# A change to a kernel

A Trainium2 kernel in Tile for eight cores. Each change is traced through the code before it is run; then its result is given, and at the end why.

## The kernel

This version passes the check below.

~~~python
import concourse.bass as bass
from concourse import mybir
BF = mybir.dt.bfloat16
F32 = mybir.dt.float32
ACT = mybir.ActivationFunctionType
ALU = mybir.AluOpType
AX = mybir.AxisListType
NEG = -1.0e30
EPS = 1e-5
def input_shard_spec():
    return {"x": (("core_a", "core_b", "hbm"), None, None, None)}
def kernel(tc, ins, outs):
    nc = tc.nc
    x = ins["x"]
    out = outs[0]
    with (
        tc.sbuf_pool(name="sb", bufs=1) as sb,
        tc.psum_pool(name="ps", bufs=1) as ps,
    ):
        def S(name, shape, dt=BF):
            return sb.tile(shape, dt, name=name)
        def P(name, shape, bank, dt=F32):
            return ps.tile(shape, dt, name=name, offset=bank * 2048)
        w_sb = S("w_sb", [128, 1024])
        x_sb = S("x_sb", [128, 12, 96])
        ident = S("ident", [128, 128])
        cmat = S("cmat", [128, 129])
        onesm = S("onesm", [128, 128])
        ones1 = S("ones1", [128, 128])
        maskc = S("maskc", [128, 4, 36])
        masks = S("masks", [128, 4, 36])
        maska = S("maska", [128, 36])
        a_bd = S("a_bd", [128, 8, 128])
        b1t = S("b1t", [128, 128])
        b2t = S("b2t", [128, 128])
        two72 = S("two72", [128, 72])
        sel = S("sel", [128, 32, 144])
        zero1 = S("zero1", [128, 128])
        nc.vector.memset(w_sb[:, 768:1024], 0.0)
        nc.vector.memset(x_sb[:], 1.0)
        nc.gpsimd.memset(zero1[:], 0.0)
        nc.vector.memset(ones1[:], 1.0)
        nc.vector.memset(onesm[:], 1.0 / 128)
        nc.vector.memset(two72[:], 2.0)
        nc.gpsimd.affine_select(
            out=ident[:], in_=ones1[:], pattern=[[-1, 128]], compare_op=ALU.is_equal,
            fill=0.0, base=0, channel_multiplier=1,
        )
        nc.sync.dma_start(out=w_sb[:, 0:768], in_=ins["L0_tok_w"][:, :])
        nc.scalar.dma_start(out=w_sb[:, 768:769], in_=ins["L0_tok_b"][:].unsqueeze(1))
        xv = x[:, :, :, :].rearrange("b c (hp ph) w -> c b ph hp w", ph=16)
        for c in range(3):
            for b in range(2):
                e = [nc.scalar, nc.gpsimd, nc.sync][c]
                e.dma_start(out=x_sb[32 * c:32 * c + 32:2, 6 * b:6 * b + 6, :], in_=xv[c, b])
                e.dma_start(
                    out=x_sb[32 * c + 1:32 * c + 32:2, 6 * b:6 * b + 6, 0:88],
                    in_=xv[c, b, :, :, 8:96],
                )
        wts = {}
        for i, nme in enumerate(["q_u", "k_u", "q_c", "v_u", "k_c", "v_c"]):
            wts[nme] = S("w" + nme, [128, 512])
            e = [nc.sync, nc.gpsimd][i % 2]
            e.dma_start(out=wts[nme][:], in_=ins["L0_attn_w_" + nme][:, :])
        wo = S("wo", [128, 4, 128])
        nc.sync.dma_start(out=wo[:], in_=ins["L0_attn_w_out"][:, :].rearrange("(c p) e -> p c e", p=128))
        wg = S("wg", [128, 8])
        nc.gpsimd.dma_start(out=wg[:], in_=ins["L0_ffn_Wg"][:, :])
        nc.gpsimd.memset(b1t[:], 0.0)
        nc.gpsimd.memset(b2t[:], 0.0)
        nc.gpsimd.dma_start(out=b1t[0:32, :], in_=ins["L0_ffn_b1"][:, :].rearrange("e (fb f) -> (e fb) f", f=128))
        nc.gpsimd.dma_start(out=b2t[0:8, :], in_=ins["L0_ffn_b2"][:, :])
        w1 = S("w1", [128, 8, 512])
        w2 = S("w2", [128, 32, 128])
        w1v = ins["L0_ffn_W1"][:, :, :].rearrange("e d f -> d e f")
        w2v = ins["L0_ffn_W2"][:, :, :].rearrange("e (fb f) d -> f (e fb) d", f=128)
        for hlf in range(2):
            nc.sync.dma_start(out=w1[:, 4 * hlf:4 * hlf + 4, :], in_=w1v[:, 4 * hlf:4 * hlf + 4, :])
        for hlf in range(2):
            nc.sync.dma_start(out=w2[:, 16 * hlf:16 * hlf + 16, :], in_=w2v[:, 16 * hlf:16 * hlf + 16, :])
        nc.vector.tensor_scalar(cmat[:, 0:128], ident[:], 1.0 / 128, None, ALU.subtract)
        nc.vector.memset(cmat[:, 128:129], 1.0 / 128)
        for im in range(2):
            sl = slice(64 * im, 64 * im + 64)
            nc.gpsimd.affine_select(
                out=masks[sl], in_=zero1[sl, 0:1].unsqueeze(1).broadcast_to([64, 4, 36]),
                pattern=[[0, 4], [-1, 36]], compare_op=ALU.is_gt, fill=NEG, base=0, channel_multiplier=1,
            )
            nc.gpsimd.affine_select(
                out=maska[sl], in_=ones1[sl, 0:36], pattern=[[1, 36]], compare_op=ALU.is_ge,
                fill=0.0, base=0, channel_multiplier=-1,
            )
            nc.gpsimd.affine_select(
                out=maskc[sl], in_=zero1[sl, 0:1].unsqueeze(1).broadcast_to([64, 4, 36]),
                pattern=[[0, 4], [-1, 36]], compare_op=ALU.is_ge, fill=NEG, base=0, channel_multiplier=1,
            )
        nc.gpsimd.memset(a_bd[:], 0.0)
        nc.gpsimd.tensor_copy(sel[:], ident[:, 0:32].unsqueeze(2).broadcast_to([128, 32, 144]))
        wT = S("wT", [128, 8, 129])
        wview = w_sb[:, :].rearrange("e (m q) -> e q m", q=8)
        for g, (q0, n) in enumerate([(0, 3), (3, 3), (6, 2)]):
            pw = P(f"pwT{g}", [128, 3, 129], g)
            for j in range(n):
                nc.tensor.matmul(pw[:, j, :], wview[:, q0 + j], cmat[:], start=True, stop=True)
            if g == 1:
                nc.scalar.copy(wT[:, q0:q0 + n, :], pw[:, 0:n, :])
            else:
                nc.vector.tensor_copy(wT[:, q0:q0 + n, :], pw[:, 0:n, :])
        xq = x_sb[:, :, :].rearrange("p bh (wp q) -> p q (bh wp)", q=16)
        hT = P("hT", [128, 72], 3)
        for q in range(8):
            nc.tensor.matmul(hT[:], wT[:, q, 0:128], xq[:, q], start=(q == 0), stop=(q == 7))
        sq = S("sq", [128, 72])
        nc.scalar.activation(sq[:], hT[:], ACT.Square)
        varp = P("varp", [128, 72], 4)
        nc.tensor.matmul(varp[:], onesm[:], sq[:], start=True, stop=True)
        std = S("std", [128, 72], F32)
        epst = S("epst", [128, 1], F32)
        nc.vector.memset(epst[:], EPS)
        nc.scalar.activation(std[:], varp[:], ACT.Sqrt, bias=epst[:])
        rst = S("rst", [128, 72], F32)
        nc.vector.reciprocal(rst[:], std[:])
        hn = S("hn", [128, 72])
        nc.vector.tensor_tensor(hn[:], hT[:], rst[:], ALU.mult)
        hc = S("hc", [128, 72])
        nc.vector.tensor_copy(hc[:], hT[:])
        acc = P("acc", [72, 129], 7)
        for q in range(8):
            nc.tensor.matmul(acc[:], xq[:, q], wT[:, q, :], start=(q == 0), stop=False)
        nc.tensor.matmul(acc[:, 0:128], two72[:], b2t[:], start=False, stop=False)
        qk = {}
        for nme, bank in [("q_u", 0), ("k_u", 1), ("q_c", 2), ("v_u", 5), ("k_c", 6)]:
            pt = P("p" + nme, [128, 4, 72], bank)
            for blk in range(4):
                nc.tensor.matmul(pt[:, blk, :], wts[nme][:, 128 * blk:128 * blk + 128], hn[:], start=True, stop=True)
            t = S("s" + nme, [128, 4, 72])
            if nme in ("q_u", "v_u"):
                nc.scalar.copy(t[:], pt[:])
            else:
                nc.vector.tensor_copy(t[:], pt[:])
            qk[nme] = t
        def scores(name, bank0, lname, rname, mask):
            p = P(name, [128, 2, 512], bank0)
            for hp in range(2):
                if mask is not None:
                    nc.tensor.matmul(p[:, hp, 0:144], ident[:], mask[:], start=True, stop=False, skip_group_check=True)
            for hp in range(2):
                for hh in range(4):
                    for im in range(2):
                        nc.tensor.matmul(
                            p[64 * im:64 * im + 36, hp, 36 * hh:36 * hh + 36],
                            qk[lname][64 * hp:64 * hp + 64, hh, 36 * im:36 * im + 36],
                            qk[rname][64 * hp:64 * hp + 64, hh, 36 * im:36 * im + 36],
                            start=(mask is None), stop=True, skip_group_check=True,
                        )
            return p
        sg = scores("sg", 3, "k_u", "q_u", masks)
        th = S("th", [128, 2, 144], F32)
        nc.scalar.activation(th[:], sg[:, :, 0:144], ACT.Tanh, scale=1.0 / 16)
        t1 = S("t1", [128, 2, 4, 36])
        nc.vector.tensor_scalar(t1[:].rearrange("p a b c -> p a (b c)"), th[:], 1.0, None, ALU.add)
        ap_ = scores("ap", 0, "v_u", "q_c", None)
        abv = a_bd[:].rearrange("p (hp hh) i -> p hp hh i", hp=2)
        for im in range(2):
            sl = slice(64 * im, 64 * im + 36)
            nc.vector.tensor_tensor(
                abv[sl, :, :, 64 * im:64 * im + 36],
                ap_[sl, :, 0:144].rearrange("p a (b c) -> p a b c", b=4),
                maska[sl].unsqueeze(1).unsqueeze(1).broadcast_to([36, 2, 4, 36]),
                ALU.mult,
            )
        su = P("su", [128, 2, 4, 36], 6)
        for hp in range(2):
            for hh in range(4):
                nc.tensor.matmul(su[:, hp, hh, :], abv[:, hp, hh, :], t1[:, hp, hh, :], start=True, stop=True)
        scp = []
        for hp, bank in ((0, 2), (1, 5)):
            p = P(f"sc{hp}", [128, 144], bank)
            nc.tensor.matmul(p[:], ident[:], maskc[:], start=True, stop=False, skip_group_check=True)
            for hh in range(4):
                for im in range(2):
                    nc.tensor.matmul(
                        p[64 * im:64 * im + 36, 36 * hh:36 * hh + 36],
                        qk["q_c"][64 * hp:64 * hp + 64, hh, 36 * im:36 * im + 36],
                        qk["k_c"][64 * hp:64 * hp + 64, hh, 36 * im:36 * im + 36],
                        start=False, stop=True, skip_group_check=True,
                    )
            scp.append(p)
        t2 = S("t2", [128, 288], F32)
        suf = su[:].rearrange("p a b c -> p (a b c)")
        nc.scalar.activation(t2[:], suf, ACT.Tanh, scale=1.0 / 32)
        u = S("u", [128, 288], F32)
        nc.vector.scalar_tensor_tensor(u[:], t2[:], 1.0, suf, ALU.add, ALU.mult)
        z = S("z", [128, 288], F32)
        for hp in range(2):
            nc.vector.scalar_tensor_tensor(
                z[:, 144 * hp:144 * hp + 144], u[:, 144 * hp:144 * hp + 144], -0.25, scp[hp][:], ALU.mult, ALU.add
            )
        m = S("m", [128, 8], F32)
        zv = z[:].rearrange("p (h k) -> p h k", k=36)
        nc.vector.tensor_reduce(m[:], zv, AX.X, ALU.max)
        d = S("d", [128, 8, 36], F32)
        nc.vector.tensor_tensor(d[:], zv, m[:].unsqueeze(2).broadcast_to([128, 8, 36]), ALU.subtract)
        pe = S("pe", [128, 8, 36])
        nc.scalar.activation(pe[:], d[:], ACT.Exp, scale=0.125)
        vps = P("vps", [128, 2, 512], 0)
        vs = S("vs", [36, 2, 512])
        for im in range(2):
            nc.tensor.matmul(vps[0:36, im, :], hn[:, 36 * im:36 * im + 36], wts["v_c"][:], start=True, stop=True)
            nc.scalar.copy(vs[:, im, :], vps[0:36, im, :])
        ptp = P("ptp", [36, 8, 128], 3, BF)
        for h in range(8):
            nc.tensor.transpose(ptp[:, h, :], pe[:, h, :], ident[:])
        pT = S("pT", [36, 8, 72])
        ptv = ptp[:].rearrange("p h (im t) -> p h im t", im=2)[:, :, :, 0:36]
        pTv = pT[:].rearrange("p h (im t) -> p h im t", im=2)
        nc.vector.tensor_copy(pTv[:, 0:4], ptv[:, 0:4])
        nc.scalar.copy(pTv[:, 4:8], ptv[:, 4:8])
        den = P("den", [128, 288], 4)
        op = P("op", [128, 4, 72], 6)
        for hp in range(2):
            nc.tensor.matmul(
                den[64 * hp:64 * hp + 64, :], ones1[0:36, 0:64],
                pT[:, 4 * hp:4 * hp + 4, :].rearrange("p a b -> p (a b)"), start=True, stop=True,
            )
            for hh in range(4):
                for im in range(2):
                    h = 2 * hh + hp
                    nc.tensor.matmul(
                        op[64 * hp:64 * hp + 64, hh, 36 * im:36 * im + 36],
                        vs[:, im, 64 * h:64 * h + 64],
                        pT[:, 4 * hp + hh, 36 * im:36 * im + 36],
                        start=True, stop=True,
                    )
        rden = S("rden", [128, 288], F32)
        nc.vector.reciprocal(rden[:], den[:])
        oT = S("oT", [128, 4, 72])
        nc.vector.tensor_tensor(oT[:].rearrange("p a b -> p (a b)"), op[:].rearrange("p a b -> p (a b)"), rden[:], ALU.mult)
        wom = S("wom", [128, 4], F32)
        nc.vector.tensor_reduce(wom[:], wo[:], AX.X, ALU.add)
        wom2 = S("wom2", [128, 4], F32)
        nc.vector.tensor_scalar(wom2[:], wom[:], 1.0 / 128, None, ALU.mult)
        woc = S("woc", [128, 4, 128])
        nc.vector.tensor_tensor(woc[:], wo[:], wom2[:].unsqueeze(2).broadcast_to([128, 4, 128]), ALU.subtract)
        h2T = P("h2T", [128, 72], 5)
        nc.tensor.matmul(h2T[:], ident[:], hc[:], start=True, stop=False)
        for c in range(4):
            nc.tensor.matmul(h2T[:], woc[:, c, :], oT[:, c, :], start=False, stop=(c == 3))
        h2 = P("h2", [72, 128], 6)
        nc.tensor.matmul(h2[:], hc[:], ident[:], start=True, stop=False)
        for c in range(4):
            nc.tensor.matmul(h2[:], oT[:, c, :], woc[:, c, :], start=False, stop=(c == 3))
        for c in range(4):
            nc.tensor.matmul(acc[:, 0:128], oT[:, c, :], wo[:, c, :], start=False, stop=False)
        h2Ts = S("h2Ts", [128, 72])
        nc.vector.tensor_copy(h2Ts[:], h2T[:])
        lg = P("lg", [72, 8], 3)
        nc.tensor.matmul(lg[:], h2Ts[:], wg[:], start=True, stop=True)
        sq2 = S("sq2", [72, 128])
        ss = S("ss", [72, 1], F32)
        nc.scalar.activation(sq2[:], h2[:], ACT.Square, scale=128 ** -0.5, accum_out=ss[:])
        vare = S("vare", [72, 1], F32)
        mhalf = S("mhalf", [72, 1], F32)
        nc.vector.memset(mhalf[:], -0.5)
        nc.gpsimd.tensor_scalar(vare[:], ss[:], EPS, 1.0, ALU.add, ALU.mult)
        rs2 = S("rs2", [72, 1], F32)
        nc.gpsimd.tensor_tensor(rs2[:], vare[:], mhalf[:], ALU.pow)
        mx8 = S("mx8", [72, 8], F32)
        nc.vector.max(mx8[:], lg[:])
        dl = S("dl", [72, 1], F32)
        nc.vector.tensor_tensor(dl[:], mx8[:, 0:1], mx8[:, 1:2], ALU.subtract)
        dlr = S("dlr", [72, 1], F32)
        nc.vector.scalar_tensor_tensor(dlr[:], dl[:], 0.5, rs2[:], ALU.mult, ALU.mult)
        tr = S("tr", [72, 1], F32)
        nc.scalar.activation(tr[:], dlr[:], ACT.Tanh)
        hr = S("hr", [72, 1], F32)
        nc.vector.tensor_scalar(hr[:], rs2[:], 0.5, None, ALU.mult)
        p12 = S("p12", [72, 2], F32)
        nc.vector.scalar_tensor_tensor(p12[:, 0:1], tr[:], 1.0, hr[:], ALU.add, ALU.mult)
        nc.vector.tensor_tensor(p12[:, 1:2], rs2[:], p12[:, 0:1], ALU.subtract)
        h2s = S("h2s", [72, 128])
        nc.vector.tensor_copy(h2s[:], h2[:])
        dg = S("dg", [72, 2, 72])
        for i in range(2):
            nc.vector.tensor_scalar(dg[:, i, :], ident[0:72, 0:72], p12[:, i:i + 1], None, ALU.mult)
        xTp = P("xTp", [128, 144], 4)
        nc.tensor.matmul(xTp[:], h2s[:], dg[:].rearrange("p a b -> p (a b)"), start=True, stop=True)
        xT = S("xT", [128, 144])
        nc.vector.tensor_copy(xT[:], xTp[:])
        groups = [(0, 6), (2, 6), (5, 6), (0, 6), (2, 6), (4, 2)]
        b0 = 0
        for gi, (bank, n) in enumerate(groups):
            nb = (n + 2) // 3
            fp = P(f"f{gi}", [128, nb, 512], bank)
            per = n // nb
            for k in range(nb):
                nc.tensor.matmul(
                    fp[:, k, 0:144 * per], b1t[:],
                    sel[:, b0 + k * per:b0 + k * per + per, :].rearrange("p a b -> p (a b)"),
                    start=True, stop=False, skip_group_check=True,
                )
            for j in range(n):
                blk = b0 + j
                nc.tensor.matmul(
                    fp[:, j // per, 144 * (j % per):144 * (j % per) + 144],
                    w1[:, blk // 4, 128 * (blk % 4):128 * (blk % 4) + 128], xT[:],
                    start=False, stop=True, skip_group_check=True,
                )
            g = S(f"g{gi}", [128, n, 144])
            nc.scalar.activation(
                g[:].rearrange("p (a b) c -> p a (b c)", a=nb), fp[:, :, 0:144 * per], ACT.Gelu
            )
            gs = S(f"gs{gi}", [128, n, 72])
            nc.vector.tensor_tensor(gs[:], g[:, :, 0:72], g[:, :, 72:144], ALU.add)
            for j in range(n):
                blk = b0 + j
                nc.tensor.matmul(acc[:, 0:128], gs[:, j, :], w2[:, blk, :], start=False, stop=(blk == 31))
            b0 += n
        ob = S("ob", [72, 128])
        mcol = S("mcol", [72, 1], F32)
        nc.vector.tensor_copy(mcol[:], acc[:, 128:129])
        nc.vector.tensor_scalar(ob[:], acc[:, 0:128], mcol[:], None, ALU.add)
        every = S("every", [72, 8, 128])
        with tc.collective(replica_groups=[list(range(8))], shared_outs=[every[:]], sems=1) as cc:
            (recv,) = cc.sems
            inc = cc.remote_dma_broadcast_einops(every[:], ob[:], remote_sem=recv, repeat="R p f -> S p R f")
            cc.wait_inc(recv, inc, acquire=[every[:]])
        nc.sync.dma_start(
            out=out[:, :, :].flatten().rearrange("(r p f) -> p r f", r=8, p=72), in_=every[:]
        )
~~~

## The check

Each version is built for the chip and then run in the instruction-level simulator with its race detector on. The run must end, and the outputs must be finite and agree with the reference within bounds. A version can fail by a data race, a semaphore race, a deadlock, NaN or inf, wrong values, a read of memory that it has not written, or a refusal by the build. The simulator fills memory that was never written with NaN and refuses most reads of bytes that still belong to an earlier tile. Tile gives a tile its slot at its first write; tiles of one tag take their slots in the order in which the code first writes them, while other ready work may be reordered; a deadlock over slots is found when the kernel is built.

## Change 1, to the kernel above

~~~diff
--- before.py
+++ after.py
@@ -2,6 +2,7 @@
 from concourse import mybir
 BF = mybir.dt.bfloat16
 F32 = mybir.dt.float32
+U32 = mybir.dt.uint32
 ACT = mybir.ActivationFunctionType
 ALU = mybir.AluOpType
 AX = mybir.AxisListType
@@ -11,320 +12,355 @@
     return {"x": (("core_a", "core_b", "hbm"), None, None, None)}
 def kernel(tc, ins, outs):
     nc = tc.nc
-    x = ins["x"]
-    out = outs[0]
     with (
         tc.sbuf_pool(name="sb", bufs=1) as sb,
         tc.psum_pool(name="ps", bufs=1) as ps,
+        tc.manual_schedule(),
     ):
-        def S(name, shape, dt=BF):
-            return sb.tile(shape, dt, name=name)
-        def P(name, shape, bank, dt=F32):
-            return ps.tile(shape, dt, name=name, offset=bank * 2048)
-        w_sb = S("w_sb", [128, 1024])
-        x_sb = S("x_sb", [128, 12, 96])
-        ident = S("ident", [128, 128])
-        cmat = S("cmat", [128, 129])
-        onesm = S("onesm", [128, 128])
-        ones1 = S("ones1", [128, 128])
-        maskc = S("maskc", [128, 4, 36])
-        masks = S("masks", [128, 4, 36])
-        maska = S("maska", [128, 36])
-        a_bd = S("a_bd", [128, 8, 128])
-        b1t = S("b1t", [128, 128])
-        b2t = S("b2t", [128, 128])
-        two72 = S("two72", [128, 72])
-        sel = S("sel", [128, 32, 144])
-        zero1 = S("zero1", [128, 128])
-        nc.vector.memset(w_sb[:, 768:1024], 0.0)
-        nc.vector.memset(x_sb[:], 1.0)
-        nc.gpsimd.memset(zero1[:], 0.0)
-        nc.vector.memset(ones1[:], 1.0)
-        nc.vector.memset(onesm[:], 1.0 / 128)
-        nc.vector.memset(two72[:], 2.0)
-        nc.gpsimd.affine_select(
-            out=ident[:], in_=ones1[:], pattern=[[-1, 128]], compare_op=ALU.is_equal,
-            fill=0.0, base=0, channel_multiplier=1,
+        _body(tc, nc, ins, outs, sb, ps)
+def _body(tc, nc, ins, outs, sb, ps):
+    x = ins["x"]
+    out = outs[0]
+    PE, DVE, AC, PL, SP = nc.tensor, nc.vector, nc.scalar, nc.gpsimd, nc.sync
+    def S(name, shape, dt=BF):
+        return sb.tile(shape, dt, name=name)
+    def P(name, shape, bank, dt=F32):
+        return ps.tile(shape, dt, name=name, offset=bank * 2048)
+    def mm(o, l, r, start, stop):
+        PE.matmul(o, l, r, start=start, stop=stop, skip_group_check=True)
+    w_sb = S("w_sb", [128, 776])
+    x_sb = S("x_sb", [128, 12, 96])
+    SP.dma_start(out=w_sb[:, 0:768], in_=ins["L0_tok_w"][:, :])
+    raw = x[:, :, :, :]
+    for c in range(3):
+        e = [AC, SP, AC][c]
+        src = bass.AP(tensor=raw.tensor, offset=raw.offset + 9216 * c,
+                      ap=[[96, 16], [8, 2], [27648, 2], [1536, 6], [1, 88]])
+        dst = x_sb[32 * c:32 * c + 32, :, 0:88].rearrange("(ph hf) (b hp) w -> ph hf b hp w", hf=2, b=2)
+        e.dma_start(out=dst, in_=src)
+    AC.preload_act_table_set("natural_log_exp_and_others")
+    wts = {}
+    for nme in ["k_u", "q_u", "v_u", "q_c", "k_c", "v_c"]:
+        wts[nme] = S("w" + nme, [128, 512])
+        SP.dma_start(out=wts[nme][:], in_=ins["L0_attn_w_" + nme][:, :])
+    wo = S("wo", [128, 4, 128])
+    SP.dma_start(out=wo[:], in_=ins["L0_attn_w_out"][:, :].rearrange("(c p) e -> p c e", p=128))
+    w1 = S("w1", [128, 8, 512])
+    w2 = S("w2", [128, 32, 128])
+    w1v = ins["L0_ffn_W1"][:, :, :].rearrange("e d f -> d e f")
+    w2v = ins["L0_ffn_W2"][:, :, :].rearrange("e (fb f) d -> f (e fb) d", f=128)
+    for hlf in range(2):
+        SP.dma_start(out=w1[:, 4 * hlf:4 * hlf + 4, :], in_=w1v[:, 4 * hlf:4 * hlf + 4, :])
+    for hlf in range(2):
+        SP.dma_start(out=w2[:, 16 * hlf:16 * hlf + 16, :], in_=w2v[:, 16 * hlf:16 * hlf + 16, :])
+    ident = S("ident", [128, 128])
+    cmat = S("cmat", [128, 129])
+    onesm = S("onesm", [128, 128])
+    ones1 = S("ones1", [128, 128])
+    zero1 = S("zero1", [128, 1])
+    maskc = S("maskc", [128, 4, 36])
+    masks = S("masks", [128, 4, 36])
+    maska = S("maska", [128, 36])
+    maskr = S("maskr", [128, 36])
+    a_bd = S("a_bd", [128, 8, 128])
+    p_bd = S("p_bd", [128, 8, 72])
+    vT = S("vT", [128, 4, 2, 64])
+    sq = S("sq", [128, 2, 64])
+    b1t = S("b1t", [128, 128])
+    b2t = S("b2t", [128, 128])
+    two72 = S("two72", [128, 72])
+    sel = S("sel", [128, 32, 144])
+    epst = S("epst", [128, 1], F32)
+    wg = S("wg", [128, 8])
+    DVE.memset(ones1[:], 1.0)
+    DVE.memset(zero1[:], 0.0)
+    DVE.memset(w_sb[:, 768:776], 0.0)
+    DVE.memset(cmat[:, 128:129], 1.0 / 128)
+    DVE.memset(epst[:], EPS)
+    DVE.memset(x_sb[96:128].rearrange("p a b -> p (a b)").bitcast(U32), 0x3F803F80)
+    DVE.memset(onesm[:], 1.0 / 128)
+    DVE.memset(sq[:], 0.0)
+    PL.affine_select(
+        out=ident[:], in_=ones1[:], pattern=[[-1, 128]], compare_op=ALU.is_equal,
+        fill=0.0, base=0, channel_multiplier=1,
+    )
+    PL.dma_start(out=w_sb[:, 768:769], in_=ins["L0_tok_b"][:].unsqueeze(1))
+    DVE.tensor_scalar(cmat[:, 0:128], ident[:], 1.0 / 128, None, ALU.subtract)
+    DVE.memset(a_bd[:], 0.0)
+    DVE.memset(p_bd[:], 0.0)
+    DVE.memset(vT[:], 0.0)
+    for im in range(2):
+        sl = slice(64 * im, 64 * im + 64)
+        PL.affine_select(
+            out=masks[sl], in_=zero1[sl].unsqueeze(1).broadcast_to([64, 4, 36]),
+            pattern=[[0, 4], [-1, 36]], compare_op=ALU.is_gt, fill=NEG, base=0, channel_multiplier=1,
         )
-        nc.sync.dma_start(out=w_sb[:, 0:768], in_=ins["L0_tok_w"][:, :])
-        nc.scalar.dma_start(out=w_sb[:, 768:769], in_=ins["L0_tok_b"][:].unsqueeze(1))
-        xv = x[:, :, :, :].rearrange("b c (hp ph) w -> c b ph hp w", ph=16)
-        for c in range(3):
-            for b in range(2):
-                e = [nc.scalar, nc.gpsimd, nc.sync][c]
-                e.dma_start(out=x_sb[32 * c:32 * c + 32:2, 6 * b:6 * b + 6, :], in_=xv[c, b])
-                e.dma_start(
-                    out=x_sb[32 * c + 1:32 * c + 32:2, 6 * b:6 * b + 6, 0:88],
-                    in_=xv[c, b, :, :, 8:96],
+    for im in range(2):
+        sl = slice(64 * im, 64 * im + 64)
+        PL.affine_select(
+            out=maska[sl], in_=ones1[sl, 0:36], pattern=[[1, 36]], compare_op=ALU.is_ge,
+            fill=0.0, base=0, channel_multiplier=-1,
+        )
+    for im in range(2):
+        sl = slice(64 * im, 64 * im + 64)
+        PL.affine_select(
+            out=maskc[sl], in_=zero1[sl].unsqueeze(1).broadcast_to([64, 4, 36]),
+            pattern=[[0, 4], [-1, 36]], compare_op=ALU.is_ge, fill=NEG, base=0, channel_multiplier=1,
+        )
+    PL.memset(b1t[:], 0.0)
+    PL.memset(b2t[:], 0.0)
+    PL.memset(two72[:], 2.0)
+    PL.dma_start(out=wg[:], in_=ins["L0_ffn_Wg"][:, :])
+    PL.dma_start(out=b1t[0:32, :], in_=ins["L0_ffn_b1"][:, :].rearrange("e (fb f) -> (e fb) f", f=128))
+    PL.dma_start(out=b2t[0:8, :], in_=ins["L0_ffn_b2"][:, :])
+    wT = S("wT", [128, 8, 129])
+    wview = w_sb[:, :].rearrange("e (m q) -> e q m", q=8)
+    pws = []
+    for g, qs in enumerate([(1, 2, 3), (4, 5, 6), (7, 0)]):
+        pw = P(f"pwT{g}", [128, 3, 129], g)
+        for j, q in enumerate(qs):
+            mm(pw[0:97, j, :], wview[:, q], cmat[:], True, True)
+        pws.append(pw)
+    DVE.tensor_copy(wT[0:97, 1:4, :], pws[0][0:97])
+    AC.copy(wT[0:97, 4:7, :], pws[1][0:97])
+    DVE.tensor_copy(wT[0:97, 7, :], pws[2][0:97, 0])
+    DVE.tensor_copy(wT[0:97, 0, :], pws[2][0:97, 1])
+    xq = x_sb[:, :, :].rearrange("p bh (wp q) -> p q (bh wp)", q=16)
+    hT = P("hT", [128, 72], 3)
+    qord = [1, 2, 3, 4, 5, 6, 7, 0]
+    for i, q in enumerate(qord):
+        mm(hT[:], wT[0:97, q, 0:128], xq[0:97, q], i == 0, i == 7)
+    hc = S("hc", [128, 72])
+    DVE.tensor_copy(hc[:], hT[:])
+    sqv = sq[:, :, 0:36]
+    AC.activation(sqv, hT[:].rearrange("p (a b) -> p a b", a=2), ACT.Square)
+    acc = P("acc", [72, 129], 7)
+    for i in range(4):
+        mm(acc[:], xq[0:97, qord[i]], wT[0:97, qord[i], :], i == 0, False)
+    pj = {}
+    def proj(nme, bank):
+        pt = P("p" + nme, [128, 4, 72], bank)
+        for blk in range(4):
+            mm(pt[:, blk, :], wts[nme][:, 128 * blk:128 * blk + 128], hc[:], True, True)
+        pj[nme] = pt
+    varp = P("varp", [128, 73], 4)
+    mm(varp[:, 0:72], onesm[:], sqv, True, True)
+    mm(varp[:, 72:73], sq[:].rearrange("p a b -> p (a b)"), onesm[:, 0:1], True, True)
+    proj("k_u", 0)
+    proj("q_u", 2)
+    proj("v_u", 1)
+    proj("q_c", 5)
+    proj("k_c", 6)
+    proj("v_c", 3)
+    for i in range(4, 8):
+        mm(acc[:], xq[0:97, qord[i]], wT[0:97, qord[i], :], False, False)
+    lnv = S("lnv", [128, 73], F32)
+    rst = S("rst", [128, 73], F32)
+    AC.activation(lnv[:], varp[:], ACT.Ln, bias=epst[:])
+    AC.activation(rst[:], lnv[:], ACT.Exp, scale=-0.5)
+    rcol = rst[:, 72:73]
+    qk = {n: S("s" + n, [128, 4, 72]) for n in ["k_u", "q_u", "v_u", "q_c", "k_c"]}
+    rb = rst[:, 0:72].unsqueeze(1).broadcast_to([128, 4, 72])
+    DVE.tensor_scalar(qk["k_u"][:], pj["k_u"][:], 1.0 / 16, None, ALU.mult)
+    DVE.tensor_tensor(qk["q_u"][:], pj["q_u"][:], rb, ALU.mult)
+    AC.copy(qk["v_u"][:], pj["v_u"][:])
+    AC.preload_act_table_set("exp_and_others")
+    PL.tensor_scalar(maskr[:], maska[:], rcol, None, ALU.mult)
+    DVE.tensor_tensor(qk["q_c"][:], pj["q_c"][:], rb, ALU.mult)
+    DVE.tensor_tensor(qk["k_c"][:], pj["k_c"][:], rb, ALU.mult)
+    def scores(p, hp, lname, rname, start):
+        for hh in range(4):
+            for im in range(2):
+                mm(
+                    p[64 * im:64 * im + 36, 36 * hh:36 * hh + 36],
+                    qk[lname][64 * hp:64 * hp + 64, hh, 36 * im:36 * im + 36],
+                    qk[rname][64 * hp:64 * hp + 64, hh, 36 * im:36 * im + 36],
+                    start, True,
                 )
-        wts = {}
-        for i, nme in enumerate(["q_u", "k_u", "q_c", "v_u", "k_c", "v_c"]):
-            wts[nme] = S("w" + nme, [128, 512])
-            e = [nc.sync, nc.gpsimd][i % 2]
-            e.dma_start(out=wts[nme][:], in_=ins["L0_attn_w_" + nme][:, :])
-        wo = S("wo", [128, 4, 128])
-        nc.sync.dma_start(out=wo[:], in_=ins["L0_attn_w_out"][:, :].rearrange("(c p) e -> p c e", p=128))
-        wg = S("wg", [128, 8])
-        nc.gpsimd.dma_start(out=wg[:], in_=ins["L0_ffn_Wg"][:, :])
-        nc.gpsimd.memset(b1t[:], 0.0)
-        nc.gpsimd.memset(b2t[:], 0.0)
-        nc.gpsimd.dma_start(out=b1t[0:32, :], in_=ins["L0_ffn_b1"][:, :].rearrange("e (fb f) -> (e fb) f", f=128))
-        nc.gpsimd.dma_start(out=b2t[0:8, :], in_=ins["L0_ffn_b2"][:, :])
-        w1 = S("w1", [128, 8, 512])
-        w2 = S("w2", [128, 32, 128])
-        w1v = ins["L0_ffn_W1"][:, :, :].rearrange("e d f -> d e f")
-        w2v = ins["L0_ffn_W2"][:, :, :].rearrange("e (fb f) d -> f (e fb) d", f=128)
-        for hlf in range(2):
-            nc.sync.dma_start(out=w1[:, 4 * hlf:4 * hlf + 4, :], in_=w1v[:, 4 * hlf:4 * hlf + 4, :])
-        for hlf in range(2):
-            nc.sync.dma_start(out=w2[:, 16 * hlf:16 * hlf + 16, :], in_=w2v[:, 16 * hlf:16 * hlf + 16, :])
-        nc.vector.tensor_scalar(cmat[:, 0:128], ident[:], 1.0 / 128, None, ALU.subtract)
-        nc.vector.memset(cmat[:, 128:129], 1.0 / 128)
-        for im in range(2):
-            sl = slice(64 * im, 64 * im + 64)
-            nc.gpsimd.affine_select(
-                out=masks[sl], in_=zero1[sl, 0:1].unsqueeze(1).broadcast_to([64, 4, 36]),
-                pattern=[[0, 4], [-1, 36]], compare_op=ALU.is_gt, fill=NEG, base=0, channel_multiplier=1,
-            )
-            nc.gpsimd.affine_select(
-                out=maska[sl], in_=ones1[sl, 0:36], pattern=[[1, 36]], compare_op=ALU.is_ge,
-                fill=0.0, base=0, channel_multiplier=-1,
-            )
-            nc.gpsimd.affine_select(
-                out=maskc[sl], in_=zero1[sl, 0:1].unsqueeze(1).broadcast_to([64, 4, 36]),
-                pattern=[[0, 4], [-1, 36]], compare_op=ALU.is_ge, fill=NEG, base=0, channel_multiplier=1,
-            )
-        nc.gpsimd.memset(a_bd[:], 0.0)
-        nc.gpsimd.tensor_copy(sel[:], ident[:, 0:32].unsqueeze(2).broadcast_to([128, 32, 144]))
-        wT = S("wT", [128, 8, 129])
-        wview = w_sb[:, :].rearrange("e (m q) -> e q m", q=8)
-        for g, (q0, n) in enumerate([(0, 3), (3, 3), (6, 2)]):
-            pw = P(f"pwT{g}", [128, 3, 129], g)
-            for j in range(n):
-                nc.tensor.matmul(pw[:, j, :], wview[:, q0 + j], cmat[:], start=True, stop=True)
-            if g == 1:
-                nc.scalar.copy(wT[:, q0:q0 + n, :], pw[:, 0:n, :])
-            else:
-                nc.vector.tensor_copy(wT[:, q0:q0 + n, :], pw[:, 0:n, :])
-        xq = x_sb[:, :, :].rearrange("p bh (wp q) -> p q (bh wp)", q=16)
-        hT = P("hT", [128, 72], 3)
-        for q in range(8):
-            nc.tensor.matmul(hT[:], wT[:, q, 0:128], xq[:, q], start=(q == 0), stop=(q == 7))
-        sq = S("sq", [128, 72])
-        nc.scalar.activation(sq[:], hT[:], ACT.Square)
-        varp = P("varp", [128, 72], 4)
-        nc.tensor.matmul(varp[:], onesm[:], sq[:], start=True, stop=True)
-        std = S("std", [128, 72], F32)
-        epst = S("epst", [128, 1], F32)
-        nc.vector.memset(epst[:], EPS)
-        nc.scalar.activation(std[:], varp[:], ACT.Sqrt, bias=epst[:])
-        rst = S("rst", [128, 72], F32)
-        nc.vector.reciprocal(rst[:], std[:])
-        hn = S("hn", [128, 72])
-        nc.vector.tensor_tensor(hn[:], hT[:], rst[:], ALU.mult)
-        hc = S("hc", [128, 72])
-        nc.vector.tensor_copy(hc[:], hT[:])
-        acc = P("acc", [72, 129], 7)
-        for q in range(8):
-            nc.tensor.matmul(acc[:], xq[:, q], wT[:, q, :], start=(q == 0), stop=False)
-        nc.tensor.matmul(acc[:, 0:128], two72[:], b2t[:], start=False, stop=False)
-        qk = {}
-        for nme, bank in [("q_u", 0), ("k_u", 1), ("q_c", 2), ("v_u", 5), ("k_c", 6)]:
-            pt = P("p" + nme, [128, 4, 72], bank)
-            for blk in range(4):
-                nc.tensor.matmul(pt[:, blk, :], wts[nme][:, 128 * blk:128 * blk + 128], hn[:], start=True, stop=True)
-            t = S("s" + nme, [128, 4, 72])
-            if nme in ("q_u", "v_u"):
-                nc.scalar.copy(t[:], pt[:])
-            else:
-                nc.vector.tensor_copy(t[:], pt[:])
-            qk[nme] = t
-        def scores(name, bank0, lname, rname, mask):
-            p = P(name, [128, 2, 512], bank0)
-            for hp in range(2):
-                if mask is not None:
-                    nc.tensor.matmul(p[:, hp, 0:144], ident[:], mask[:], start=True, stop=False, skip_group_check=True)
-            for hp in range(2):
-                for hh in range(4):
-                    for im in range(2):
-                        nc.tensor.matmul(
-                            p[64 * im:64 * im + 36, hp, 36 * hh:36 * hh + 36],
-                            qk[lname][64 * hp:64 * hp + 64, hh, 36 * im:36 * im + 36],
-                            qk[rname][64 * hp:64 * hp + 64, hh, 36 * im:36 * im + 36],
-                            start=(mask is None), stop=True, skip_group_check=True,
-                        )
-            return p
-        sg = scores("sg", 3, "k_u", "q_u", masks)
-        th = S("th", [128, 2, 144], F32)
-        nc.scalar.activation(th[:], sg[:, :, 0:144], ACT.Tanh, scale=1.0 / 16)
-        t1 = S("t1", [128, 2, 4, 36])
-        nc.vector.tensor_scalar(t1[:].rearrange("p a b c -> p a (b c)"), th[:], 1.0, None, ALU.add)
-        ap_ = scores("ap", 0, "v_u", "q_c", None)
-        abv = a_bd[:].rearrange("p (hp hh) i -> p hp hh i", hp=2)
+    sg = P("sg", [128, 2, 512], 0)
+    for hp in range(2):
+        mm(sg[:, hp, 0:144], ident[:], masks[:].rearrange("p a b -> p (a b)"), True, False)
+    for hp in range(2):
+        scores(sg[:, hp, :], hp, "k_u", "q_u", False)
+    aps = []
+    for hp, bank in ((0, 2), (1, 4)):
+        a = P(f"ap{hp}", [128, 144], bank)
+        scores(a, hp, "v_u", "q_c", True)
+        aps.append(a)
+    th = S("th", [128, 2, 144], F32)
+    t1 = S("t1", [128, 2, 4, 36])
+    for hp in range(2):
+        AC.activation(th[:, hp], sg[:, hp, 0:144], ACT.Tanh, scale=rcol)
+        PL.tensor_scalar(t1[:, hp].rearrange("p a b -> p (a b)"), th[:, hp], 1.0, None, ALU.add)
+    for hp in range(2):
         for im in range(2):
             sl = slice(64 * im, 64 * im + 36)
-            nc.vector.tensor_tensor(
-                abv[sl, :, :, 64 * im:64 * im + 36],
-                ap_[sl, :, 0:144].rearrange("p a (b c) -> p a b c", b=4),
-                maska[sl].unsqueeze(1).unsqueeze(1).broadcast_to([36, 2, 4, 36]),
+            DVE.tensor_tensor(
+                a_bd[sl, 4 * hp:4 * hp + 4, 64 * im:64 * im + 36],
+                aps[hp][sl].rearrange("p (b c) -> p b c", b=4),
+                maskr[sl].unsqueeze(1).broadcast_to([36, 4, 36]),
                 ALU.mult,
             )
-        su = P("su", [128, 2, 4, 36], 6)
-        for hp in range(2):
-            for hh in range(4):
-                nc.tensor.matmul(su[:, hp, hh, :], abv[:, hp, hh, :], t1[:, hp, hh, :], start=True, stop=True)
-        scp = []
-        for hp, bank in ((0, 2), (1, 5)):
-            p = P(f"sc{hp}", [128, 144], bank)
-            nc.tensor.matmul(p[:], ident[:], maskc[:], start=True, stop=False, skip_group_check=True)
-            for hh in range(4):
-                for im in range(2):
-                    nc.tensor.matmul(
-                        p[64 * im:64 * im + 36, 36 * hh:36 * hh + 36],
-                        qk["q_c"][64 * hp:64 * hp + 64, hh, 36 * im:36 * im + 36],
-                        qk["k_c"][64 * hp:64 * hp + 64, hh, 36 * im:36 * im + 36],
-                        start=False, stop=True, skip_group_check=True,
-                    )
-            scp.append(p)
-        t2 = S("t2", [128, 288], F32)
-        suf = su[:].rearrange("p a b c -> p (a b c)")
-        nc.scalar.activation(t2[:], suf, ACT.Tanh, scale=1.0 / 32)
-        u = S("u", [128, 288], F32)
-        nc.vector.scalar_tensor_tensor(u[:], t2[:], 1.0, suf, ALU.add, ALU.mult)
-        z = S("z", [128, 288], F32)
-        for hp in range(2):
-            nc.vector.scalar_tensor_tensor(
-                z[:, 144 * hp:144 * hp + 144], u[:, 144 * hp:144 * hp + 144], -0.25, scp[hp][:], ALU.mult, ALU.add
+    AC.copy(vT[:, :, :, 0:36], pj["v_c"][:].rearrange("p a (b c) -> p a b c", b=2))
+    scp = []
+    for hp, bank in ((0, 6), (1, 2)):
+        p = P(f"sc{hp}", [128, 144], bank)
+        scp.append(p)
+    mm(scp[0][:], ident[:], maskc[:].rearrange("p a b -> p (a b)"), True, False)
+    scores(scp[0], 0, "q_c", "k_c", False)
+    su = P("su", [128, 2, 4, 36], 5)
+    for hp in range(2):
+        for hh in range(4):
+            mm(su[:, hp, hh, :], a_bd[:, 4 * hp + hh, :], t1[:, hp, hh, :], True, True)
+    mm(scp[1][:], ident[:], maskc[:].rearrange("p a b -> p (a b)"), True, False)
+    scores(scp[1], 1, "q_c", "k_c", False)
+    vwp = P("vwp", [128, 8, 128], 0)
+    vw = S("vw", [128, 8, 128])
+    for hp in range(2):
+        for hh in range(4):
+            mm(
+                vwp[:, 4 * hp + hh, :],
+                vT[64 * hp:64 * hp + 64, hh].rearrange("p a b -> p (a b)"),
+                wo[64 * hp:64 * hp + 64, hh, :], True, True,
             )
-        m = S("m", [128, 8], F32)
-        zv = z[:].rearrange("p (h k) -> p h k", k=36)
-        nc.vector.tensor_reduce(m[:], zv, AX.X, ALU.max)
-        d = S("d", [128, 8, 36], F32)
-        nc.vector.tensor_tensor(d[:], zv, m[:].unsqueeze(2).broadcast_to([128, 8, 36]), ALU.subtract)
-        pe = S("pe", [128, 8, 36])
-        nc.scalar.activation(pe[:], d[:], ACT.Exp, scale=0.125)
-        vps = P("vps", [128, 2, 512], 0)
-        vs = S("vs", [36, 2, 512])
-        for im in range(2):
-            nc.tensor.matmul(vps[0:36, im, :], hn[:, 36 * im:36 * im + 36], wts["v_c"][:], start=True, stop=True)
-            nc.scalar.copy(vs[:, im, :], vps[0:36, im, :])
-        ptp = P("ptp", [36, 8, 128], 3, BF)
-        for h in range(8):
-            nc.tensor.transpose(ptp[:, h, :], pe[:, h, :], ident[:])
-        pT = S("pT", [36, 8, 72])
-        ptv = ptp[:].rearrange("p h (im t) -> p h im t", im=2)[:, :, :, 0:36]
-        pTv = pT[:].rearrange("p h (im t) -> p h im t", im=2)
-        nc.vector.tensor_copy(pTv[:, 0:4], ptv[:, 0:4])
-        nc.scalar.copy(pTv[:, 4:8], ptv[:, 4:8])
-        den = P("den", [128, 288], 4)
-        op = P("op", [128, 4, 72], 6)
-        for hp in range(2):
-            nc.tensor.matmul(
-                den[64 * hp:64 * hp + 64, :], ones1[0:36, 0:64],
-                pT[:, 4 * hp:4 * hp + 4, :].rearrange("p a b -> p (a b)"), start=True, stop=True,
-            )
-            for hh in range(4):
-                for im in range(2):
-                    h = 2 * hh + hp
-                    nc.tensor.matmul(
-                        op[64 * hp:64 * hp + 64, hh, 36 * im:36 * im + 36],
-                        vs[:, im, 64 * h:64 * h + 64],
-                        pT[:, 4 * hp + hh, 36 * im:36 * im + 36],
-                        start=True, stop=True,
-                    )
-        rden = S("rden", [128, 288], F32)
-        nc.vector.reciprocal(rden[:], den[:])
-        oT = S("oT", [128, 4, 72])
-        nc.vector.tensor_tensor(oT[:].rearrange("p a b -> p (a b)"), op[:].rearrange("p a b -> p (a b)"), rden[:], ALU.mult)
-        wom = S("wom", [128, 4], F32)
-        nc.vector.tensor_reduce(wom[:], wo[:], AX.X, ALU.add)
-        wom2 = S("wom2", [128, 4], F32)
-        nc.vector.tensor_scalar(wom2[:], wom[:], 1.0 / 128, None, ALU.mult)
-        woc = S("woc", [128, 4, 128])
-        nc.vector.tensor_tensor(woc[:], wo[:], wom2[:].unsqueeze(2).broadcast_to([128, 4, 128]), ALU.subtract)
-        h2T = P("h2T", [128, 72], 5)
-        nc.tensor.matmul(h2T[:], ident[:], hc[:], start=True, stop=False)
-        for c in range(4):
-            nc.tensor.matmul(h2T[:], woc[:, c, :], oT[:, c, :], start=False, stop=(c == 3))
-        h2 = P("h2", [72, 128], 6)
-        nc.tensor.matmul(h2[:], hc[:], ident[:], start=True, stop=False)
-        for c in range(4):
-            nc.tensor.matmul(h2[:], oT[:, c, :], woc[:, c, :], start=False, stop=(c == 3))
-        for c in range(4):
-            nc.tensor.matmul(acc[:, 0:128], oT[:, c, :], wo[:, c, :], start=False, stop=False)
-        h2Ts = S("h2Ts", [128, 72])
-        nc.vector.tensor_copy(h2Ts[:], h2T[:])
-        lg = P("lg", [72, 8], 3)
-        nc.tensor.matmul(lg[:], h2Ts[:], wg[:], start=True, stop=True)
-        sq2 = S("sq2", [72, 128])
-        ss = S("ss", [72, 1], F32)
-        nc.scalar.activation(sq2[:], h2[:], ACT.Square, scale=128 ** -0.5, accum_out=ss[:])
-        vare = S("vare", [72, 1], F32)
-        mhalf = S("mhalf", [72, 1], F32)
-        nc.vector.memset(mhalf[:], -0.5)
-        nc.gpsimd.tensor_scalar(vare[:], ss[:], EPS, 1.0, ALU.add, ALU.mult)
-        rs2 = S("rs2", [72, 1], F32)
-        nc.gpsimd.tensor_tensor(rs2[:], vare[:], mhalf[:], ALU.pow)
-        mx8 = S("mx8", [72, 8], F32)
-        nc.vector.max(mx8[:], lg[:])
-        dl = S("dl", [72, 1], F32)
-        nc.vector.tensor_tensor(dl[:], mx8[:, 0:1], mx8[:, 1:2], ALU.subtract)
-        dlr = S("dlr", [72, 1], F32)
-        nc.vector.scalar_tensor_tensor(dlr[:], dl[:], 0.5, rs2[:], ALU.mult, ALU.mult)
-        tr = S("tr", [72, 1], F32)
-        nc.scalar.activation(tr[:], dlr[:], ACT.Tanh)
-        hr = S("hr", [72, 1], F32)
-        nc.vector.tensor_scalar(hr[:], rs2[:], 0.5, None, ALU.mult)
-        p12 = S("p12", [72, 2], F32)
-        nc.vector.scalar_tensor_tensor(p12[:, 0:1], tr[:], 1.0, hr[:], ALU.add, ALU.mult)
-        nc.vector.tensor_tensor(p12[:, 1:2], rs2[:], p12[:, 0:1], ALU.subtract)
-        h2s = S("h2s", [72, 128])
-        nc.vector.tensor_copy(h2s[:], h2[:])
-        dg = S("dg", [72, 2, 72])
-        for i in range(2):
-            nc.vector.tensor_scalar(dg[:, i, :], ident[0:72, 0:72], p12[:, i:i + 1], None, ALU.mult)
-        xTp = P("xTp", [128, 144], 4)
-        nc.tensor.matmul(xTp[:], h2s[:], dg[:].rearrange("p a b -> p (a b)"), start=True, stop=True)
-        xT = S("xT", [128, 144])
-        nc.vector.tensor_copy(xT[:], xTp[:])
-        groups = [(0, 6), (2, 6), (5, 6), (0, 6), (2, 6), (4, 2)]
-        b0 = 0
-        for gi, (bank, n) in enumerate(groups):
-            nb = (n + 2) // 3
-            fp = P(f"f{gi}", [128, nb, 512], bank)
-            per = n // nb
-            for k in range(nb):
-                nc.tensor.matmul(
-                    fp[:, k, 0:144 * per], b1t[:],
-                    sel[:, b0 + k * per:b0 + k * per + per, :].rearrange("p a b -> p (a b)"),
-                    start=True, stop=False, skip_group_check=True,
-                )
-            for j in range(n):
-                blk = b0 + j
-                nc.tensor.matmul(
-                    fp[:, j // per, 144 * (j % per):144 * (j % per) + 144],
-                    w1[:, blk // 4, 128 * (blk % 4):128 * (blk % 4) + 128], xT[:],
-                    start=False, stop=True, skip_group_check=True,
-                )
-            g = S(f"g{gi}", [128, n, 144])
-            nc.scalar.activation(
-                g[:].rearrange("p (a b) c -> p a (b c)", a=nb), fp[:, :, 0:144 * per], ACT.Gelu
-            )
-            gs = S(f"gs{gi}", [128, n, 72])
-            nc.vector.tensor_tensor(gs[:], g[:, :, 0:72], g[:, :, 72:144], ALU.add)
-            for j in range(n):
-                blk = b0 + j
-                nc.tensor.matmul(acc[:, 0:128], gs[:, j, :], w2[:, blk, :], start=False, stop=(blk == 31))
-            b0 += n
-        ob = S("ob", [72, 128])
-        mcol = S("mcol", [72, 1], F32)
-        nc.vector.tensor_copy(mcol[:], acc[:, 128:129])
-        nc.vector.tensor_scalar(ob[:], acc[:, 0:128], mcol[:], None, ALU.add)
-        every = S("every", [72, 8, 128])
-        with tc.collective(replica_groups=[list(range(8))], shared_outs=[every[:]], sems=1) as cc:
-            (recv,) = cc.sems
-            inc = cc.remote_dma_broadcast_einops(every[:], ob[:], remote_sem=recv, repeat="R p f -> S p R f")
-            cc.wait_inc(recv, inc, acquire=[every[:]])
-        nc.sync.dma_start(
-            out=out[:, :, :].flatten().rearrange("(r p f) -> p r f", r=8, p=72), in_=every[:]
-        )
+    wgp = P("wgp", [128, 8], 4)
+    mm(wgp[:], cmat[:, 0:128], wg[:], True, True)
+    t2 = S("t2", [128, 2, 144], F32)
+    u = S("u", [128, 2, 144], F32)
+    z = S("z", [128, 2, 144], F32)
+    m = S("m", [128, 2, 4], F32)
+    d = S("d", [128, 2, 4, 36], F32)
+    pe = S("pe", [128, 2, 4, 36])
+    sm = S("sm", [128, 2, 4], F32)
+    rs = S("rs", [128, 2, 4], F32)
+    pn = S("pn", [128, 2, 4, 36])
+    def f2(t):
+        return t.rearrange("p a b -> p (a b)")
+    for hp in range(2):
+        AC.activation(t2[:, hp], f2(su[:, hp]), ACT.Tanh, scale=1.0 / 32)
+    AC.activation(vw[:, 0:4], vwp[:, 0:4], ACT.Copy, scale=rcol)
+    for hp in range(2):
+        DVE.scalar_tensor_tensor(u[:, hp], t2[:, hp], 1.0, f2(su[:, hp]), ALU.add, ALU.mult)
+        DVE.scalar_tensor_tensor(z[:, hp], u[:, hp], -0.25, scp[hp][:], ALU.mult, ALU.add)
+        zv = z[:, hp].rearrange("p (h k) -> p h k", k=36)
+        DVE.tensor_reduce(m[:, hp], zv, AX.X, ALU.max)
+        DVE.tensor_tensor(d[:, hp], zv, m[:, hp].unsqueeze(2).broadcast_to([128, 4, 36]), ALU.subtract)
+        AC.activation(pe[:, hp], d[:, hp], ACT.Exp, scale=0.125)
+    AC.preload_act_table_set("gelu_and_others")
+    AC.activation(vw[:, 4:8], vwp[:, 4:8], ACT.Copy, scale=rcol)
+    wgc = S("wgc", [128, 8])
+    DVE.tensor_copy(wgc[:], wgp[:])
+    for hp in range(2):
+        DVE.tensor_reduce(sm[:, hp], pe[:, hp], AX.X, ALU.add)
+        DVE.reciprocal(rs[:, hp], sm[:, hp])
+        DVE.tensor_tensor(pn[:, hp], pe[:, hp], rs[:, hp].unsqueeze(2).broadcast_to([128, 4, 36]), ALU.mult)
+    PL.tensor_copy(sel[:], ident[:, 0:32].unsqueeze(2).broadcast_to([128, 32, 144]))
+    ptp = P("ptp", [128, 8, 36], 3)
+    for hp in range(2):
+        for hh in range(4):
+            for im in range(2):
+                mm(ptp[64 * im:64 * im + 36, 4 * hp + hh, :], pn[:, hp, hh, :],
+                   ident[:, 64 * im:64 * im + 36], True, True)
+    for hp in range(2):
+        h4 = slice(4 * hp, 4 * hp + 4)
+        DVE.tensor_copy(p_bd[0:36, h4, 0:36], ptp[0:36, h4, :])
+        AC.copy(p_bd[64:100, h4, 36:72], ptp[64:100, h4, :])
+    for h in range(8):
+        mm(acc[:, 0:128], p_bd[:, h, :], vw[:, h, :], False, h == 7)
+    h2T = P("h2T", [128, 72], 5)
+    mm(h2T[:], ident[:], hc[:], True, False)
+    for h in range(8):
+        mm(h2T[:], vw[:, h, :], p_bd[:, h, :], False, h == 7)
+    st6 = S("st6", [72, 6], F32)
+    mv = S("mv", [72, 2], F32)
+    rs2 = S("rs2", [72, 1], F32)
+    h2s = S("h2s", [72, 128])
+    mcol = S("mcol", [72, 1], F32)
+    h2Ts = S("h2Ts", [128, 72])
+    DVE.bn_stats(st6[:], acc[:, 0:128])
+    AC.copy(h2Ts[:], h2T[:])
+    DVE.bn_aggr(mv[:], st6[:])
+    PL.tensor_scalar(rs2[:], mv[:, 1:2], EPS, -0.5, ALU.add, ALU.pow)
+    DVE.tensor_scalar(h2s[:], acc[:, 0:128], mv[:, 0:1], None, ALU.subtract)
+    AC.copy(mcol[:], acc[:, 128:129])
+    lg = P("lg", [72, 8], 4)
+    mm(lg[:], h2Ts[:], wgc[:], True, True)
+    mx8 = S("mx8", [72, 8], F32)
+    dl = S("dl", [72, 2], F32)
+    tr = S("tr", [72, 2], F32)
+    DVE.max(mx8[:], lg[:])
+    DVE.scalar_tensor_tensor(dl[:, 0:1], mx8[:, 0:1], mx8[:, 1:2], rs2[:], ALU.subtract, ALU.mult)
+    DVE.scalar_tensor_tensor(dl[:, 1:2], mx8[:, 1:2], mx8[:, 0:1], rs2[:], ALU.subtract, ALU.mult)
+    AC.activation(tr[:], dl[:], ACT.Tanh, scale=0.5)
+    ih = S("ih", [72, 72])
+    DVE.tensor_scalar(ih[:], ident[0:72, 0:72], rs2[:], 0.5, ALU.mult, ALU.mult)
+    dg = S("dg", [72, 2, 72])
+    for i in range(2):
+        DVE.scalar_tensor_tensor(dg[:, i, :], ih[:], tr[:, i:i + 1], ih[:], ALU.mult, ALU.add)
+    xTp = P("xTp", [128, 144], 6)
+    mm(xTp[:], h2s[:], f2(dg[:]), True, True)
+    xT = S("xT", [128, 144])
+    DVE.tensor_copy(xT[:], xTp[:])
+    groups = [(0, 1, 2), (1, 2, 3), (3, 2, 3), (5, 2, 3), (1, 2, 3), (3, 2, 2), (0, 1, 2)]
+    fps = []
+    b0s = []
+    b0 = 0
+    for bank, nb, per in groups:
+        b0s.append(b0)
+        b0 += nb * per
+    assert b0 == 32
+    def bias(gi):
+        bank, nb, per = groups[gi]
+        fp = P(f"f{gi}", [128, nb, 512], bank)
+        fps.append(fp)
+        for k in range(nb):
+            s0 = b0s[gi] + k * per
+            mm(fp[:, k, 0:144 * per], b1t[:], f2(sel[:, s0:s0 + per, :]), True, False)
+    def ffn1(gi):
+        bank, nb, per = groups[gi]
+        for j in range(nb * per):
+            blk = b0s[gi] + j
+            mm(fps[gi][:, j // per, 144 * (j % per):144 * (j % per) + 144],
+               w1[:, blk // 4, 128 * (blk % 4):128 * (blk % 4) + 128], xT[:], False, True)
+    def gelu(gi):
+        bank, nb, per = groups[gi]
+        n = nb * per
+        g = S(f"g{gi}", [128, n, 144])
+        AC.activation(g[:].rearrange("p (a b) c -> p a (b c)", a=nb), fps[gi][:, :, 0:144 * per], ACT.Gelu)
+        gs = S(f"gs{gi}", [128, n, 72])
+        DVE.tensor_tensor(gs[:], g[:, :, 0:72], g[:, :, 72:144], ALU.add)
+        return gs
+    def ffn2(gi, gs):
+        bank, nb, per = groups[gi]
+        for j in range(nb * per):
+            blk = b0s[gi] + j
+            mm(acc[:, 0:128], gs[:, j, :], w2[:, blk, :], False, blk == 31)
+    bias(0)
+    bias(1)
+    ffn1(0)
+    ffn1(1)
+    gss = [gelu(0)]
+    bias(2)
+    ffn1(2)
+    gss.append(gelu(1))
+    mm(acc[:, 0:128], two72[:], b2t[:], False, False)
+    ffn2(0, gss[0])
+    bias(3)
+    ffn1(3)
+    gss.append(gelu(2))
+    for gi in range(4, 7):
+        bias(gi)
+        ffn1(gi)
+        gss.append(gelu(gi - 1))
+        ffn2(gi - 3, gss[gi - 3])
+    gss.append(gelu(6))
+    for gi in range(4, 7):
+        ffn2(gi, gss[gi])
+    ob = S("ob", [72, 128])
+    DVE.tensor_scalar(ob[:], acc[:, 0:128], mcol[:], None, ALU.add)
+    every = S("every", [72, 8, 128])
+    with tc.collective(replica_groups=[list(range(8))], shared_outs=[every[:]], sems=1) as cc:
+        (recv,) = cc.sems
+        inc = cc.remote_dma_broadcast_einops(every[:], ob[:], remote_sem=recv, repeat="R p f -> S p R f")
+        cc.wait_inc(recv, inc, acquire=[every[:]])
+    SP.dma_start(out=out[:, :, :].flatten().rearrange("(r p f) -> p r f", r=8, p=72), in_=every[:])
~~~

### Trace

1. Hunks, in order.
 - A `U32` dtype is added. `tc.manual_schedule()` is entered and the body moves to `_body`, so the printed order becomes each engine's order.
 - Input loads: `w_sb` shrinks to 776 columns, and `x_sb` comes from three DMAs with hand-built sources and a split-partition destination.
 - Setup: a packed memset of `x_sb[96:128]`; new tiles `p_bd`, `vT`, `maskr`, and a padded `sq`.
 - Embedding contracts over 97 rows. The normaliser uses Ln and Exp, with `rcol` as a per-token column.
 - Attention applies the normaliser late. `vw` folds V with `wo`, and `p_bd` replaces `pT`.
 - The second norm uses `bn_stats` on `acc`; the router uses `wgc`; the FFN is pipelined in seven groups.
 - The collective is unchanged.

2. Embedding weights. `wview` has 776/8 = 97 values of m. Columns 0 to 767 come from SP, column 768 from PL after `DVE.memset(w_sb[:, 768:776], 0.0)`. Thus m=96 holds the bias at q=0 and zero for q=1..7. `pw[0:97]` is written, and only `[0:97]` is copied to `wT`. The slot order (1,2,3), (4,5,6), (7,0) matches the copies, since `pws[2][0:97, 0]` goes to q=7 and `pws[2][0:97, 1]` to q=0. All eight are filled before `hT`.

3. Does the U32 memset yield exact bf16 ones? The Trainium skill's VectorE page says compute is fp32 and integers are exact only below 2^24. The constant 0x3F803F80 equals 0x7F007F times 128, and 0x7F007F has 23 bits, so fp32 holds it exactly. Row length is 1152 bf16, that is 576 words. Partition 96 is 1.0 as needed.

4. The x loads. The source offsets are 9216c + 96ph + 8hf + 27648b + 1536hp + w, for w below 88. The old odd partitions took `8:96` into `0:88`, so hf=1 agrees; even ones lose columns 88 to 95. `xq` reads 16wp+q with wp at most 5 and q at most 7, so 87 is the last column. Nothing unwritten is read if addresses land as written.

5. Do they land so? `rearrange("(ph hf) (b hp) w -> ph hf b hp w", ...)` makes dim 0 step two partitions with count 16, and dim 1 step one partition with count 2. The Trainium skill's DMA page warns that a non-leading SBUF dim stepping whole partitions builds and runs but mis-addresses on trn2: data runs along the same partition. If the simulator does the same, odd partitions 1, 3, ..., 95 keep NaN, and the matmuls into `hT` read unwritten memory. If it indexes flat, or the builder folds (16,2) into one 32-partition walk, the destination is right. The lowering of this access pattern is not printed. This remains an open risk, not a finding that follows from the lines.

6. First normaliser. `sq` is zeroed as [128,2,64], then Square fills `0:36` of each half. `varp[:, 0:72]` takes `sqv`, and `varp[:, 72:73]` takes the 128 padded tokens against `onesm[:, 0:1]`. The second `start=True` clears bits only, so the first data stays. Pads give Ln(1e-5), hence rst about 316, which is finite. All 73 columns are written before `lnv` reads them.

7. Scores. `sk_u` is raw k/16, `sq_u` has the column factor, and `th` applies `scale=rcol` on rows: this reproduces k·q/16 with both factors. Masked entries reach at most about 3e32, finite, and Tanh gives -1. `v_u` stays raw and `maskr = maska*rcol` supplies its row factor. Mask matmuls set bits over all 128 partitions of banks 0 and 1 before the accumulating scores. `ap` reads only rows 64im..64im+35, all written.

8. PSUM reuse in printed order. `pk_u` (0), `pq_u` (2) and `pv_u` (1) follow the `wT` copies. `sg` (0,1) follows the reads of `pk_u` and `pv_u`. `ap0` (2) follows the `q_u` read; `ap1` (4) follows Ln. `su` (5) and `sc0` (6) follow the `q_c` and `k_c` reads. `sc1` (2) is first written after the `ap0` multiplies. `vwp` takes 8*128*4 = 4096 bytes, banks 0 and 1, after both Tanh reads. `wgp` (4) follows `ap1`; `ptp` (3) follows the `vT` copy; `h2T` (5) follows both `su` readers. Could a writer precede an old reader and lock up? None does here.

9. V fold and softmax. `vT[64hp.., hh]` times `wo[64hp.., hh]` gives head 2hh+hp, as before. `vT` pads are zero, so 316 times zero stays zero. Pad rows of `z` are 0, so `pn` is finite. `ptp` selects queries with `ident[:, 64im:64im+36]`, so `p_bd` gets rows 0:36, columns 0:36 and rows 64:100, columns 36:72, the rest zero from memset. The two copies read partitions 0:36 and 64:100, different quadrants of bank 3.

10. Second norm. `acc` gains uncentred attention; `bn_stats` and `bn_aggr` give mean and variance, and `h2s` subtracts the mean. `wgc` is (I-1/128)·wg, so logits match. Reading `acc` between matmuls is legal with a wait, and later `start=False` writes add because its bits stay set. `dl[:,1]` is the negative of `dl[:,0]`, so `ih*tr+ih` gives both gate weights. The extra bf16 rounding of `ih` is small.

11. FFN. Counts 2+6+6+6+6+4+2 = 32. First trip: f0 in bank 0, f1 in 1 and 2, after `vwp` and `sc1` reads. Middle: `bias(4)` on banks 1 and 2 comes after `gelu(1)`. `bias(5)` on 3 and 4 follows `gelu(2)`, appended before the loop. Last: `bias(6)` on bank 0 follows `gelu(0)`. f3 covers 5 and 6 after the `h2Ts` and `xT` reads. `ffn2` runs 0; then 1, 2, 3; then 4, 5, 6, and blk 31 is last.

12. Operands. PL touches only SBUF: `maskr`, `t1`, `rs2`, `sel`. Each DVE operation has at most one PSUM tensor. `AC.activation(..., ACT.Copy, scale=rcol)` uses a [128,1] SBUF scale; the ScalarE page allows pointer scales, without a line specific to Copy. `preload_act_table_set` before Tanh in the Gelu set might need another load, which the skill says the compiler back end inserts.

13. Weighing. Arithmetic, banks, order and initialisation close. The riskiest new access is the split-partition destination of step 5; in flat indexing its `(ph hf)` order writes every partition 0 to 95 exactly, and step 4 closes the columns. If the split is taken literally as on the chip, unwritten rows would be met first. A pass is the likelier forecast.

Verdict before the run: it passes the check (chance of passing: 66 in 100).

### Result

The version was refused by the build.

~~~text
AssertionError: tensor_scalar on nc.gpsimd: op0=add and op1=pow must each be one of bypass, add, subtract, mult, max, min, is_equal, is_gt, is_ge, is_le, is_lt, the Pool engine's TENSOR_SCALAR op set (neuron-cc: NCC_IXCG966 "Instruction engine check failed (Pool)"; a bit-vector op pair is a Vector-engine-only form there, NCC_IBIR766). not_equal and the bit-vector ops run on nc.vector.tensor_scalar; divide, pow, mod and abs_max on neither engine's tensor_scalar
~~~

## Trying a fix

The message refuses a `tensor_scalar` on `nc.gpsimd` with op0 `add` and op1 `pow`. Only `PL.tensor_scalar(rs2[:], mv[:, 1:2], EPS, -0.5, ALU.add, ALU.pow)` has that pair. The change set it off by merging two Pool instructions of the passing kernel: a `tensor_scalar` with `add` and `mult` into `vare`, and a `tensor_tensor` with `pow` against `mhalf`. Step 12 checked only that `rs2` is in SBUF, not its operations. The message bars `pow` from both engines' `tensor_scalar`, so moving the line to DVE is no cure. The repair must supply (variance + EPS) to the power -0.5 in `rs2` before `dl` and `ih` read it. The two-instruction form does so and was accepted before. The other Pool `tensor_scalar` lines, `maskr` and `t1`, use `mult` and `add`, both listed; no other line uses `pow`.

~~~diff
--- before.py
+++ after.py
@@ -281,5 +281,9 @@
     AC.copy(h2Ts[:], h2T[:])
     DVE.bn_aggr(mv[:], st6[:])
-    PL.tensor_scalar(rs2[:], mv[:, 1:2], EPS, -0.5, ALU.add, ALU.pow)
+    vare = S("vare", [72, 1], F32)
+    mhalf = S("mhalf", [72, 1], F32)
+    DVE.memset(mhalf[:], -0.5)
+    PL.tensor_scalar(vare[:], mv[:, 1:2], EPS, 1.0, ALU.add, ALU.mult)
+    PL.tensor_tensor(rs2[:], vare[:], mhalf[:], ALU.pow)
     DVE.tensor_scalar(h2s[:], acc[:, 0:128], mv[:, 0:1], None, ALU.subtract)
     AC.copy(mcol[:], acc[:, 128:129])
~~~

The `add` and `mult` pair is on the message's list, and the `tensor_tensor` with `pow` stood in the passing kernel on the same shapes and dtype. Both new tiles are [72, 1] in fp32, 4 bytes a partition each, and both are written before `rs2` needs them. The risk lies in what the refusal hid: later lines were not yet built, and the split-partition `x_sb` destination of step 5 has not run. A pass is somewhat likelier than not. Chance of passing: 62 in 100.

The patched version was refused by the build.

~~~text
ValueError: Unable to balance aps with more than 3 dims for APs x_sb_103 and x with shapes [16, 24, 1, 1, 88] and [16, 2, 2, 6, 88]; aps [[2304, 16], [96, 24], [1, 1], [1, 1], [1, 88]] and [[96, 16], [8, 2], [27648, 2], [1536, 6], [1, 88]]
Generated at kernel.py:40
ant_traceback:   File "test.py", line 543, in test_kernel
_ret = kernel(tc, ins, outs)
File "kernel.py", line 20, in kernel
_body(tc, nc, ins, outs, sb, ps)
File "kernel.py", line 40, in _body
e.dma_start(out=dst, in_=src)
I-105: ACT DMACopy out=[sym_ap(x_sb_103)] in=[sym_ap(x)] queue=qActDynamicHW mode=Copy oob_is_err=True cce_op=AluOpType.bypass single_packet=False ant_dge_precooked=False  update:S[DMAHW0_88]+=16 layer=timed_kernel
~~~

### A second try, on top of the first

The `pow` refusal is gone, and a second fault that it hid now shows. The message refuses an ACT DMA from `x` into `x_sb`. The source access pattern has five dims of 16, 2, 2, 6 and 88. In `dst`, partitions step two rows of 1152, which is 2304, by 16; hf (1152), b (576) and hp (96) fuse into 96 by 24. The source steps 8, 27648 and 1536 do not fuse, so matching both sides takes more than 3 dims. The change set this off by folding twelve DMAs into three. Fixing hf and b leaves 16, 6 and 88 on both sides, the form in which the passing kernel loaded odd partitions. A split over b alone would keep hf, a partition step outside dim 0, so both are split. All three channels share the loop; the other loads keep their earlier access patterns.

~~~diff
--- before.py
+++ after.py
@@ -32,11 +32,13 @@
     x_sb = S("x_sb", [128, 12, 96])
     SP.dma_start(out=w_sb[:, 0:768], in_=ins["L0_tok_w"][:, :])
-    raw = x[:, :, :, :]
+    xv = x[:, :, :, :].rearrange("b c (hp ph) w -> c b ph hp w", ph=16)
     for c in range(3):
         e = [AC, SP, AC][c]
-        src = bass.AP(tensor=raw.tensor, offset=raw.offset + 9216 * c,
-                      ap=[[96, 16], [8, 2], [27648, 2], [1536, 6], [1, 88]])
-        dst = x_sb[32 * c:32 * c + 32, :, 0:88].rearrange("(ph hf) (b hp) w -> ph hf b hp w", hf=2, b=2)
-        e.dma_start(out=dst, in_=src)
+        for b in range(2):
+            for hf in range(2):
+                e.dma_start(
+                    out=x_sb[32 * c + hf:32 * c + 32:2, 6 * b:6 * b + 6, 0:88],
+                    in_=xv[c, b, :, :, 8 * hf:8 * hf + 88],
+                )
     AC.preload_act_table_set("natural_log_exp_and_others")
     wts = {}
~~~

Each of the twelve DMAs now has dims of 16, 6 and 88 on both sides, and the partitions step by 2 in dim 0 alone. Over hf, b and c they fill partitions 0 to 95, columns 0 to 87, which with the ones in partition 96 is all that `xq` reads for q up to 7. Two refusals have hidden the simulator run so far, so a race, an ordering fault under the manual schedule or a numeric miss may still show; a pass is somewhat likelier. Chance of passing: 66 in 100.

The patched version passed the check.

The run confirms that both refusals are gone and the result is right in the simulator; the patched version was not run on a chip. The patch cures both faults for the check. It gives up the fused `rs2` instruction and the three-DMA load, and returns to twelve. The addition into `vare` could also go on `DVE`. No run tested the DMA split over b alone.

## Why change 1 failed

The deciding rule comes from the build's message: an ALU op must belong to the set that the engine allows for that instruction. Before the change the power was a separate Pool `tensor_tensor` with `mhalf`, and the `tensor_scalar` before it used listed ops only.

A second rule comes from the next refusal: on each side of a DMA at most 3 dims may remain once those that fuse are fused. Dims that fuse on one side still count when the other side cannot fuse them. The old loads fixed channel, image and the parity of the SBUF partition for each DMA, so three dims were left on each side.

On a chip. The build refuses this version, so no program exists and nothing reaches a chip.

The trace in hindsight. Step 12 went wrong. "PL touches only SBUF: `maskr`, `t1`, `rs2`, `sel`" checked memory and took the ops as legal; step 10 did not open the `rs2` line either. The printed code gave a warning: the earlier kernel kept a separate `mhalf` tile and an otherwise idle `1.0, ALU.mult` in the preceding Pool call, where a fused call would have been shorter. Step 12's list of Pool work also omits `ident`, the other masks, and the memsets of `b1t`, `b2t` and `two72`.

Step 5 picked out the right access for the wrong reason. It weighed where the data would land, but never counted the dims of source and destination, and the build refused the DMA before any byte could move. Whether the simulator would have indexed the split partitions flat is not settled, since the patched version no longer has that destination. Step 13 ranked unwritten rows as the first possible failure, but a build check comes before any read.

To carry over. When a change fuses two operations into one `tensor_scalar`, check each ALU op against the set that the engine allows for that instruction, not only the operands' memory. A `pow` that was accepted in a Pool `tensor_tensor` does not make it legal in `tensor_scalar`. When a change folds several DMAs into one, count the dims that each side needs before asking where the data lands.
